# A change to a kernel

A Trainium2 kernel in raw Bass. Each change is traced through the code before it is run; then its result is given, and at the end why.

## The inputs

From the reference program:

~~~python
kernel_name = 'mk_adj_preln_d2_adj_128_f04f2d'
~~~

The reference program's inputs, by name, type and shape:

~~~text
x: float32 [8192, 128]
adj: float32 [8192, 8192]
L0_gnn_W: float32 [128, 128]
L0_gnn_b: float32 [128]
L0_gnn_a_s: float32 [128, 1]
L0_gnn_a_r: float32 [128, 1]
L1_gnn_weight: float32 [128, 128]
L1_gnn_bias: float32 [128]
~~~

## The kernel

This version passes the check below. Parts that the changes do not touch are left out, as marked.

~~~python
# ... lines 1 to 3 stand in the diff
F32, BF16 = mybir.dt.float32, mybir.dt.bfloat16
I32, U32, U16 = mybir.dt.int32, mybir.dt.uint32, mybir.dt.uint16
ALU, ACT, AX = mybir.AluOpType, mybir.ActivationFunctionType, mybir.AxisListType
P = 128
N = 8192
D = 128
T = N // P
WORDS = 1024
PLANES = N // WORDS
BLOCKS = WORDS // P
BANK = 512
VSCALE = 4096.0
BATCH = 4
BATCHES = T // BATCH
EPS = 1e-5
ALPHA = 0.2
MASKED = -9e15
LOWEST = -3.4028234663852886e38
GROUPS = [(12, 16, 24), (1, 11, 48), (28, 20, 24), (48, 16, 16)]
NG = len(GROUPS)
MOST = max(n for _, n, _ in GROUPS)
CLASSES = [min(512 // n, 46) for _, n, _ in GROUPS]
SLOTS = [[22, 12, 11, 10, 9, 9, 8, 7, 7, 7, 6, 6, 5, 5, 4, 3],
# ... lines 27 to 29 left out
RANKED = [(g, i, k) for g in range(4) for i, k in enumerate(SLOTS[g])]
NR = len(RANKED)
FIRST = [sum(n for _, n, _ in GROUPS[:g]) for g in range(NG)]
STREAM = [t for a, n, _ in GROUPS for t in range(a, a + n)] + [0]
TAKEN = {t: 48 if t < 3 else 40 if t < 5 else 32 if t < 12 else 24 if t < 47 else 16 for t in range(1, T)}
WIDTH = {t: TAKEN[t] if t < 40 else 16 for t in range(1, T)}
FULL = {t: WIDTH[t] if TAKEN[t] > WIDTH[t] else WIDTH[t] - 1 for t in range(1, T)}
LISTS = D + D
S, RS, OWN, OFF, LEN, ROW, ROW1, OWN1, LIST = range(9)
# ... lines 39 to 41 left out
DENSE_FROM = 27
# ... lines 43 to 45 left out
HUB_CLASSES = [(0, 1, 14), (1, 2, 10), (2, 4, 8), (4, 10, 6), (10, 25, 4), (25, 66, 3), (66, 128, 2)]
HUB_TILES = 3
HUB_ROUNDS = [18, 8, 7, 6, 6, 5, 5, 5]
HUB_LIST = 8 * sum(HUB_ROUNDS)
# ... lines 50 to 52 left out
CHUNKS = 4
ENDS = [sum(n for _, n, _ in GROUPS[:g + 1]) - 1 for g in range(4)]
LOADS = [15, 22, 40, 56]
RECORDS = 12
RESULTS = 8
def ring_plan(slots, size):
    first, at = [], 0
# ... lines 60 to 84 left out
A_AT, A_LEFT = ring_plan(A_SLOTS, RING)
A_COUNT = gather_counts(A_SLOTS)
Y_SLOTS = A_SLOTS[DENSE_FROM:]
Y_AT, Y_LEFT = ring_plan(Y_SLOTS, RING)
# ... lines 89 to 91 left out
TOP = P // len(GROUPS)
OVER = 10
C_SLOTS = [WIDE[g] if i == 0 else k for g, i, k in RANKED]
C_SLOTS[HUB_AT:HUB_AT] = [SEG] * HUB_TILES
NC = len(C_SLOTS)
C_AT, C_LEFT = best_plan(C_SLOTS, [RING, SIDE])
# ... lines 98 to 120 left out
def ranked_tile(n):
    return n if n < HUB_AT else n - HUB_TILES
# ... lines 123 to 125 left out
HOT = 6
# ... lines 127 to 155 left out
def build(nc, x, adj, W0, b0, a_s, a_r, W1, b1, out):
    ctx = ExitStack()
    with ctx:
# ... lines 159 to 162 left out
        def sem(name):
            return ctx.enter_context(nc.semaphore(name))
# ... lines 165 to 172 left out
        segments = nc.dram_tensor("segments", [HUB_TILES * P, SEG], U32).ap()
# ... lines 174 to 178 left out
        xs = ring_flat[:, 0:N].rearrange("p (t d) -> p t d", d=D)
# ... lines 180 to 182 left out
        hub_in = [wbuf[:, i * WORDS:(i + 1) * WORDS] for i in range(2)]
        rec_all = [sb(f"rec_all{i}", [P, max(n * (LISTS + LIST + w) for _, n, w in GROUPS[i::2])]) for i in range(2)]
        rec = [rec_all[g % 2][:, 0:n * (LISTS + LIST + w)].rearrange("p (n c) -> p n c", n=n)
               for g, (_, n, w) in enumerate(GROUPS)]
        rec_u = [r.bitcast(U32) for r in rec]
        srec = [sb(f"srec{g}", [P, n, LIST + w]) for g, (_, n, w) in enumerate(GROUPS)]
# ... lines 189 to 191 left out
        y_save = rec_all[0][:, 0:(NR - DENSE_FROM) * D].rearrange("p (m d) -> p m d", d=D)
# ... lines 193 to 200 left out
        x1_in, own_in = ([a_buf[:, 0, (HOT + i) * WORDS + j * BANK:(HOT + i) * WORDS + (j + 1) * BANK].rearrange(
            "p (u d) -> p u d", d=D) for j in range(2)] for i in range(2))
        hub_max = a_buf[:, 1, 0:HUB_CLASSES[0][2] * D].rearrange("p (s d) -> p s d", d=D)
        hub_out = a_buf[:, 1, HUB_CLASSES[0][2] * D:(HUB_CLASSES[0][2] + 1) * D]
        hub_iota_i = a_buf[:, 1, 2 * WORDS:3 * WORDS].bitcast(I32)
        hub_iota = a_buf[:, 1, 3 * WORDS:4 * WORDS]
        hub_list = a_buf[:, 1, 4 * WORDS:4 * WORDS + HUB_LIST]
# ... lines 208 to 228 left out
        bit_mask = sb("bit_mask", [P, PLANES], I32)
        bit_node = sb("bit_node", [P, PLANES])
        class_no = sb("class_no", [P, max(CLASSES)])
        zeros = sb("zeros", [P, BANK])
        ones_row = sb("ones_row", [P, P])
        row_no = sb("row_no", [P, T], I32)
        label = sb("label", [P, T])
# ... lines 236 to 245 left out
        b1_rep = sb("b1_rep", [P, D])
        stats = sb("stats", [P, PLANES, 6])
        mv = sb("mv", [P, T, 2])
        eps_col = sb("eps_col", [P, 1])
        log_var = sb("log_var", [P, T])
        rstd = sb("rstd", [P, T])
        shift = sb("shift", [P, T])
# ... lines 253 to 255 left out
        rs_col = sb("rs_col", [P, T, 2])
# ... lines 257 to 261 left out
        V = sb("V", [P, WORDS])
        words = sb("words", [P, 48])
        words_i = sb("words_i", [P, 48], I32)
# ... lines 265 to 268 left out
        with_own = sb("with_own", [P, T])
        without = sb("without", [P, T])
        own = sb("own", [P, T])
        degree = sb("degree", [P, T])
        flags = sb("flags", [P, 2 * T])
# ... lines 274 to 277 left out
        one_hot = sb("one_hot", [P, BANK], BF16)
        rank_f = sb("rank_f", [P, MOST])
        rank = sb("rank", [P, 4, MOST], U32)
        e_sc = [sb(f"e_sc{i}", [P, 49]) for i in range(2)]
        prob = [sb(f"prob{i}", [P, 49]) for i in range(2)]
        m_neg = [sb(f"m_neg{i}", [P, 1]) for i in range(2)]
        l_sum = sb("l_sum", [P, BATCH])
        l_inv = sb("l_inv", [P, 1])
        t_stats = sb("t_stats", [P, 6])
        x_sum = sb("x_sum", [P, BATCH])
# ... lines 288 to 294 left out
        hub_x, hub_n, hub_nT, hub_y = sb("hub_x", [P, D]), w0_sb, w0_rhs[:, 0:D], b0_rep
# ... lines 296 to 299 left out
        hub_over = sb("hub_over", [P, PLANES])
        hub_step = sb("hub_step", [P, 1])
# ... lines 302 to 305 left out
        psH = [ps(f"psH{i}", [P, BANK]) for i in range(2)]
# ... lines 307 to 310 left out
        none_col, own_col = log_var, shift
# ... lines 312 to 314 left out
        over_top = stage[0][0:TOP, :, 0:D]
        turned_out = hT
        columns = [h[:].rearrange("p u d -> p (u d)") for h in hn]
        s_xin, s_w, s_b1, s_c0, s_c1, s_c2, s_const, s_waug, s_waug_sb, s_held, s_constants = (
            sem(n) for n in ("s_xin", "s_w", "s_b1", "s_c0", "s_c1", "s_c2", "s_const", "s_waug", "s_waug_sb", "s_held",
                             "s_constants"))
        s_a = [sem(f"s_a{i}") for i in range(2)]
        s_packed, s_wcopy, s_fill, s_drained, s_wtr, s_wt = (
            sem(n) for n in ("s_packed", "s_wcopy", "s_fill", "s_drained", "s_wtr", "s_wt"))
        s_wst = [sem(f"s_wst{i}") for i in range(2)]
        s_var, s_log, s_scale, s_rstd, s_hn, s_tr, s_hT, s_mm, s_row = (
            sem(n) for n in ("s_var", "s_log", "s_scale", "s_rstd", "s_hn", "s_tr", "s_hT", "s_mm", "s_row"))
        s_tab = [sem(f"s_tab{i}") for i in range(2)]
        s_mean, s_meanrow, s_neutral, s_tabn = (sem(n) for n in ("s_mean", "s_meanrow", "s_neutral", "s_tabn"))
        s_onehot, s_counted, s_ranked, s_rec = (sem(n) for n in ("s_onehot", "s_counted", "s_ranked", "s_rec"))
        s_recin, s_srec = sem("s_recin"), sem("s_srec")
        s_rows = [sem(f"s_rows{i}") for i in range(BUFS)]
        s_tin = [sem(f"s_tin{i}") for i in range(RESULTS)]
        s_raw, s_shift, s_square = (sem(n) for n in ("s_raw", "s_shift", "s_square"))
        s_e, s_p, s_scaled, s_summed, s_att, s_tnorm, s_tlog, s_tscale, s_turned, s_copied, s_times, s_yrow = (
            sem(n) for n in ("s_e", "s_p", "s_scaled", "s_summed", "s_att", "s_tnorm", "s_tlog", "s_tscale", "s_turned",
                             "s_copied", "s_times", "s_yrow"))
        s_result = [sem(f"s_result{i}") for i in range(RESULTS)]
        s_yzero, s_ysum, s_ptable = (sem(n) for n in ("s_yzero", "s_ysum", "s_ptable"))
        s_yin = [sem(f"s_yin{i}") for i in range(2)]
        s_split = sem("s_split")
        s_pscat = sem("s_pscat")
        s_rT, s_rTsb, s_rrow = sem("s_rT"), sem("s_rTsb"), sem("s_rrow")
        s_hmax, s_hexp, s_hstep = ([sem(f"{n}{l}") for l in range(2)] for n in ("s_hmax", "s_hexp", "s_hstep"))
        s_hin, s_htr, s_hwt, s_hmm, s_hst = (
            [sem(f"{n}{l}") for l in range(3)] for n in ("s_hin", "s_htr", "s_hwt", "s_hmm", "s_hst"))
        s_hrow = [[sem(f"s_hrow{l}{i}") for i in range(2)] for l in range(3)]
# ... lines 347 to 354 stand in the diff
                                                                       "s_segin"))
        s_lowst, s_doubled = sem("s_lowst"), sem("s_doubled")
        s_overlist, s_overrows, s_overmax, s_overtop = (sem(n) for n in ("s_overlist", "s_overrows", "s_overmax", "s_overtop"))
        s_hot, s_turnedout, s_final = (sem(n) for n in ("s_hot", "s_turnedout", "s_final"))
        s_bankout = [sem(f"s_bankout{i}") for i in range(2)]
        s_best = sem("s_best")
        s_max, s_prefill, s_hubmax, s_hubout, s_hubdone = (
            sem(n) for n in ("s_max", "s_prefill", "s_hubmax", "s_hubout", "s_hubdone"))
        s_gin, s_gfree, s_gout, s_gst = (sem(n) for n in ("s_gin", "s_gfree", "s_gout", "s_gst"))
        def y_stored(last):
# ... lines 365 to 370 left out
        def _(sp):
            def load_tile(n):
                for c in range(CHUNKS):
                    cols = slice(c * (N // CHUNKS), (c + 1) * (N // CHUNKS))
                    sp.dma_start(a_buf[:, n % 2, cols], adj[STREAM[n] * P:(STREAM[n] + 1) * P, cols]).then_inc(
# ... lines 376 to 409 left out
            sp.dma_start(a_buf[:, 0, :], r_row.to_broadcast([P, N])).then_inc(s_hin[0], 16)
            sp.wait_ge(s_constants, 1)
            sp.dma_start(y_table[1:P + 1, D:2 * D], zeros[:, 0:D]).then_inc(s_yzero, 16)
            sp.dma_start(y_table[0:1, :], zeros[0:1, 0:2 * D]).then_inc(s_yzero, 16)
# ... lines 414 to 432 left out
            for g, (_, _, w) in enumerate(GROUPS):
                many = min(OVER, w - WIDE[g])
                sp.dma_start(over_list[g * TOP:(g + 1) * TOP, 0:many],
                             records[g][0:TOP, LISTS + LIST + WIDE[g]:LISTS + LIST + WIDE[g] + many]).then_inc(s_overlist, 16)
            for i, b in enumerate(SPLIT_ORDER):
# ... lines 438 to 442 left out
                if i >= 2:
                    sp.wait_ge(s_split, i - 1)
                sp.dma_start(stage[i % 2][:, :, 0:D], y_table[b * BATCH * P + 1:(b + 1) * BATCH * P + 1, 0:D].rearrange(
# ... lines 446 to 452 stand in the diff
                    "(u p) d -> p u d", p=P), hT[c % 2][:]).then_inc(s_pst[c % 2], 16)
            sp.dma_start(p_table[0:1, :], lowest_row[:]).then_inc(s_lowst, 16)
            sp.wait_ge(s_bitsfree, DENSE_BATCHES * BLOCKS)
            for c in range(2):
                sp.dma_start(hub_in[c], adj[0:P, c * WORDS:(c + 1) * WORDS]).then_inc(s_hubin[c], 16)
# ... lines 458 to 460 left out
            sp.sem_inc(s_ptable, 1)
            sp.wait_ge(s_overmax, 2)
            for g in range(len(GROUPS)):
                sp.dma_start(over_top[:, g, :], over_max[g * TOP:(g + 1) * TOP, :]).then_inc(s_overtop, 16)
            for c in range(2, PLANES):
                sp.wait_ge(s_chunk, c - 1)
                sp.dma_start(hub_in[c % 2], adj[0:P, c * WORDS:(c + 1) * WORDS]).then_inc(s_hubin[c % 2], 16)
            sp.wait_ge(s_slots, 1)
            at = 0
            for a, b, n in HUB_CLASSES:
                rows = segments[at:at + (b - a) * n, :].rearrange("(r s) k -> r (s k)", s=n)
                sp.dma_start(rows, hub_slots[a:b, 0:n * SEG]).then_inc(s_segst, 16)
                at += (b - a) * n
            sp.dma_start(segments[at:HUB_TILES * P, :], zeros[0:HUB_TILES * P - at, 0:SEG].bitcast(U32)).then_inc(
# ... lines 475 to 477 left out
            for z in range(HUB_TILES):
                sp.wait_ge(s_max, HUB_AT + z + 1)
# ... lines 480 to 482 left out
            at = 0
# ... lines 484 to 487 left out
            sp.wait_ge(s_hubout, 1)
            sp.dma_start(out[0:P, :], hub_out).then_inc(s_hubdone, 16)
# ... lines 490 to 865 left out
        def _(pe):
# ... lines 867 to 942 left out
            def turn_rows(n):
# ... lines 944 to 947 left out
                for q in AT_STEP[n - 2]:
                    pe.wait_ge(s_tnorm, q + 1)
                    last = pe.transpose(psT[:, q % 2, :], hn[0][:, q % BATCH, :], ident[:])
                last.then_inc(s_turned, 1)
            def times_w1(n):
                pe.wait_ge(s_copied, TURNS[n] + 1)
                for q in AT_STEP[n - 2]:
                    last = pe.matmul(psT[:, 2 + q % 2, :], hT[0][:, q % BATCH, :], w1_sb[:], start=True, stop=True)
                last.then_inc(s_times, 1)
            def dense_transpose(l, t, c):
# ... lines 958 to 963 left out
                for j in range(BATCH):
                    at = (c * BATCH + j) * P
                    last = pe.transpose(psF[:, j * P:(j + 1) * P], a_buf[:, 0, at:at + P], ident[:])
                last.then_inc(s_htr[l], 1)
            def dense_sum(l, t, c):
                pe.wait_ge(s_hwt[l], t * BATCHES + (c + 1))
                pe.wait_ge(s_hrow[l][c % 2], (t * (BATCHES // 2) + (c // 2 + 1)) * 16)
                for j in range(BATCH):
                    last = pe.matmul(psV[0][:, 0:D], [hn[1], hT[1]][c % 2][:, j, :], stage[c % 2][:, j, 0:D],
# ... lines 973 to 1019 left out
            def transpose_p(c):
# ... lines 1021 to 1023 left out
                for j in range(BATCH):
                    last = pe.transpose(psT[:, j, :], hn[c % 2][:, j, :], ident[:])
                last.then_inc(s_ptr, 1)
            pe.wait_ge(s_yrow, len(TURNS))
            for c in range(DENSE_BATCHES):
                if c >= 2:
                    pe.wait_ge(s_relu, c - 1)
                for i, b in enumerate(BLOCK_ORDER):
# ... lines 1032 to 1034 left out
                    for k in range(PLANES):
                        at = (b * PLANES + k) * D
                        for part in range(3):
                            last = pe.matmul(psA[c % 2], y_part[part][:, at:at + D],
# ... lines 1039 to 1046 left out
            def turn_back(n):
# ... lines 1048 to 1050 left out
                for j, b in enumerate(banks):
# ... lines 1052 to 1056 left out
                    at = j % 2 * BANK
                    pe.matmul(psO[b % len(psO)][:, 0:width], results[:, n % RESULTS, :], hot[:, c % HOT, at:at + width],
                              start=(ranked_tile(n) == FIRST[g]), stop=(n == GROUP_LAST[g])).then_inc(s_turnedout, 1)
            def turn_rows_back(b):
                pe.wait_ge(s_copied, len(TURNS) + b + 1)
                if b >= 2:
                    pe.wait_ge(s_final, b - 1)
                for u in range(BANKS[b][2]):
                    last = pe.transpose(psN[b % 2][:, u * P:(u + 1) * P], columns[b % 2][:, u * P:(u + 1) * P], ident[:])
                last.then_inc(s_turned, 1)
            for n in range(NC):
                if segment_tile(n) is None:
                    turn_back(n)
                if n == HUB_AT:
                    pe.wait_ge(s_final, len([b for m in range(HUB_AT) for b in turns_behind(m)]))
# ... lines 1072 to 1076 left out
            with pe.If(general(pe) > 0):
# ... lines 1078 to 1084 left out
                with pe.Fori(0, T) as t:
                    for c in range(BATCHES):
                        dense_transpose(2, t, c)
                        if c > 0:
                            dense_sum(2, t, c - 1)
# ... lines 1090 to 1095 stand in the diff
            dve.memset(flags[:], 0.0)
            dve.memset(lowest_row[:], NONE)
            for q in range(NR):
                dve.memset(slot_no[:, q:q + 1], float(A_SLOTS[q]))
            dve.drain()
            for g, n in enumerate(WIDE):
                dve.memset(slot_no[:, FIRST[g]:FIRST[g] + 1], float(n))
            dve.drain()
            for g, n in enumerate(WIDE):
                dve.memset(slot_no[0:TOP, FIRST[g]:FIRST[g] + 1], float(min(SLOTS[g][0], n + OVER)))
            dve.memset(hub_cap[:], float(HUB_CLASSES[-1][2] * SEG))
            dve.sem_inc(s_gfree, 1)
# ... lines 1108 to 1132 left out
            dve.sem_inc(s_constants, 1)
# ... lines 1134 to 1144 left out
            dve.tensor_tensor(b0_rest[:], b0_rest[:], b0_bf[:, 1, :], ALU.subtract)
            for i in range(2):
                part = b0_parts[:, 0, i * (D + 2):(i + 1) * (D + 2)]
                dve.tensor_scalar(part, b0_bf[:, 0, :], ident[:, 0:1], None, ALU.mult)
                dve.drain()
                dve.scalar_tensor_tensor(part, b0_bf[:, 1, :], ident[:, 1:2], part, ALU.mult, ALU.add)
                dve.drain()
                dve.scalar_tensor_tensor(part, b0_rest[:], ident[:, 2:3], part, ALU.mult, ALU.add)
# ... lines 1153 to 1168 stand in the diff
                dve.drain()
                dve.tensor_scalar(h_mean[:], h_mean[:], 1.0 / N, None, ALU.mult)
                dve.drain().then_inc(s_mean, 1)
            def mean_row():
                dve.wait_ge(s_meanrow, 1)
                dve.tensor_copy(neutral[0:1, 0:D], psH[0][0:1, 0:D])
                dve.memset(neutral[0:1, D:D + 1], MASKED)
                dve.drain().then_inc(s_neutral, 1)
            def extract(n):
                t = STREAM[n]
                taken, w = TAKEN[t], WIDTH[t]
                g = [i for i, (a, m, _) in enumerate(GROUPS) if a <= t < a + m][0]
                src = psV[n % 2][:]
# ... lines 1182 to 1222 stand in the diff
                a, n, w = GROUPS[g]
                cols = slice(a, a + n)
                m = CLASSES[g]
# ... lines 1226 to 1243 stand in the diff
                dve.tensor_copy(rec_u[g][:, :, LISTS + ROW], row_no[:, cols])
                dve.tensor_copy(rec_u[g][:, :, LISTS + ROW1], label[:, cols])
                for value in sorted({FULL[t] for t in range(a, a + n)}):
                    ts = [t for t in range(a, a + n) if FULL[t] == value]
                    dve.tensor_scalar(flags[:, ts[0]:ts[-1] + 1], degree[:, ts[0]:ts[-1] + 1], float(value), None,
                                      ALU.is_ge)
                dve.drain()
# ... lines 1251 to 1276 stand in the diff
                if i == 0:
                    dve.wait_ge(s_srec, 16 * (g + 1))
                    dve.tensor_tensor(flags[:, T + q:T + q + n], srec[g][:, :, LEN], slot_no[:, q:q + n], ALU.is_gt)
                if q >= 2:
# ... lines 1281 to 1311 stand in the diff
                        dve.wait_ge(s_hin[0], 32)
                        dve.wait_ge(s_a[1], 16 * CHUNKS * (T // 2))
                    else:
                        dve.wait_ge(s_hin[1], (t + 1) * 48)
                r = a_buf[:, 0, c * WORDS:(c + 1) * WORDS]
                a = a_buf[:, 1, c * WORDS:(c + 1) * WORDS]
                s = rs_col[:, 0, 1:2] if l == 0 else rs_col[:, bass.ds(t, 1), 1]
                dve.tensor_scalar(V[:], r, s, None, ALU.add)
                dve.drain()
                dve.scalar_tensor_tensor(V[:], V[:], ALPHA, V[:], ALU.mult, ALU.max)
# ... lines 1322 to 1332 left out
            def dense_close(l, t):
# ... lines 1334 to 1344 left out
                dve.tensor_scalar(hub_shift[:], hub_mv[:, 0:1], -1.0, None, ALU.mult)
                dve.drain().then_inc(s_hstep[l], 1)
            def split_y(i):
                b = SPLIT_ORDER[i]
                if i == 0:
                    dve.wait_ge(s_hstep[0], 8)
                dve.wait_ge(s_yin[i % 2], 16 * (i // 2 + 1))
                product = stage[i % 2][:, :, 0:D]
# ... lines 1353 to 1366 stand in the diff
                c, b = n // BLOCKS, BLOCK_ORDER[n % BLOCKS]
                if n % BLOCKS == 0:
                    dve.wait_ge(s_wordsin[c % 2], 16 * (c // 2 + 1))
                if n == 1:
                    dve.wait_ge(s_rec, 16 * NR)
                if n >= 3:
                    dve.wait_ge(s_bitsfree, n - 2)
                for k in range(PLANES):
                    last = dve.tensor_scalar(
                        bit_rows[n % 3][:, k, :].bitcast(U16).rearrange("p (u n) -> p u n", n=P),
# ... lines 1377 to 1384 stand in the diff
                if n - 1 in ENDS:
                    rank_rows(ENDS.index(n - 1))
                if n < T - 1:
# ... lines 1388 to 1398 left out
                if n == STEP[-1]:
                    for g in range(2, NG):
                        lists = srec_u[g][:, :, LIST:]
# ... lines 1402 to 1423 left out
                    unpack(FIRST_BITS.index(splits))
            def sum_rows(m):
                k, at = Y_SLOTS[m], Y_AT[m]
# ... lines 1427 to 1439 stand in the diff
                    unpack(n)
                for s in LATER_SPLITS.get(n, ()):
# ... lines 1442 to 1444 left out
            for g in range(2, NG):
                lists = srec_u[g][:, :, LIST:]
                dve.tensor_scalar(lists, lists, 0.5, None, ALU.mult)
            dve.drain().then_inc(s_doubled, 1)
            dve.wait_ge(s_bitsfree, DENSE_BATCHES * BLOCKS)
            dve.wait_ge(s_iota, 1)
            dve.tensor_copy(hub_iota, hub_iota_i)
            for g, (a, n, _) in enumerate(GROUPS):
                for j in range(GROUP_HOTS[g]):
                    at = hot_column(g, 0, j)
                    end = hot_column(g, n - 1, j) + 1
                    dve.tensor_scalar(hot_row[:, at:end:GROUP_HOTS[g]], srec_u[g][:, :, ROW].bitcast(I32), 1.0,
                                      -float((a + j * OCTET) * P), ALU.mult, ALU.add)
            dve.drain().then_inc(s_constants, 1)
            dve.tensor_tensor(none_col[:, 1:T], degree[:, 1:T], own[:, 1:T], ALU.add)
            dve.tensor_scalar(own_col[:, 1:T], own[:, 1:T], 0.5, LOWEST, ALU.is_lt, ALU.mult)
            dve.drain()
            dve.tensor_scalar(none_col[:, 1:T], none_col[:, 1:T], 0.5, LOWEST, ALU.is_lt, ALU.mult)
            dve.drain()
            def hub_round(n):
                c = [i for i in range(PLANES) if sum(HUB_ROUNDS[:i]) <= n][-1]
# ... lines 1466 to 1500 stand in the diff
                dve.wait_ge(s_rows[n % BUFS], C_COUNT[n])
                if n >= RESULTS:
                    if segment_tile(n - RESULTS) is not None:
                        dve.wait_ge(s_best, 16 * HUB_TILES)
                    else:
                        g = RANKED[ranked_tile(n - RESULTS)][0]
                        dve.wait_ge(s_turnedout, turned(n - RESULTS, GROUP_BANKS[g]))
                top = segment_tile(n) is None and RANKED[ranked_tile(n)][1] == 0
                if segment_tile(n) is None and ranked_tile(n) >= DENSE_FROM:
# ... lines 1510 to 1526 stand in the diff
                dve.wait_ge(s_turned, len(TURNS) + b + 1)
                dve.wait_ge(s_yin[b % 2], bank_loads(b))
                if b >= 2:
                    dve.wait_ge(s_bankout[b % 2], 16 * (b // 2))
# ... lines 1531 to 1557 stand in the diff
                    c = HOTS.index((n, j))
                    width = min(WORDS, GROUPS[g][1] * P - j * WORDS)
                    if c >= HOT:
                        dve.wait_ge(s_turnedout, hot_used(c - HOT))
                    dve.tensor_scalar(hot[:, c % HOT, 0:width], hub_iota[:, 0:width],
                                      hot_row[:, hot_column(g, i, j):hot_column(g, i, j) + 1], None,
                                      ALU.is_equal).then_inc(s_hot, 1)
            dve.wait_ge(s_overrows, 16 * OVER)
            dve.tensor_reduce(over_max, over_rows.rearrange("p s d -> p d s"), AX.X, ALU.max)
# ... lines 1567 to 1637 left out
~~~

## The check

Each version is built for the chip and then run in the instruction-level simulator with its race detector on. The run must end, and the outputs must be finite and agree with the reference within bounds. A version can fail by a data race, a semaphore race, a deadlock, NaN or inf, wrong values, a read of memory that it has not written, or a refusal by the build. The simulator fills memory that was never written with NaN and refuses most reads of bytes that still belong to an earlier tile.

## Change 1, to the kernel above

~~~diff
--- before.py
+++ after.py
@@ -1,3 +1,4 @@
+import itertools
 from contextlib import ExitStack
 import concourse.bass as bass
 from concourse import mybir
@@ -347,8 +348,8 @@
         s_hp = sem("s_hp")
         s_flagin, s_flagmm, s_flag = (sem(n) for n in ("s_flagin", "s_flagmm", "s_flag"))
         s_wordsin = [sem(f"s_wordsin{i}") for i in range(2)]
-        s_unpacked, s_bits, s_bitsfree, s_relu, s_ptr, s_prow = (
-            sem(n) for n in ("s_unpacked", "s_bits", "s_bitsfree", "s_relu", "s_ptr", "s_prow"))
+        s_own, s_bits, s_bitsfree, s_relu, s_ptr, s_prow = (
+            sem(n) for n in ("s_own", "s_bits", "s_bitsfree", "s_relu", "s_ptr", "s_prow"))
         s_pst = [sem(f"s_pst{i}") for i in range(2)]
         s_hubin = [sem(f"s_hubin{i}") for i in range(2)]
         s_iota, s_chunk, s_slots, s_segst, s_segin = (sem(n) for n in ("s_iota", "s_chunk", "s_slots", "s_segst",
@@ -446,7 +447,7 @@
                     "(u p) d -> p u d", p=P)).then_inc(s_yin[i % 2], 16)
             for c in range(DENSE_BATCHES):
                 if c + 2 < DENSE_BATCHES:
-                    sp.wait_ge(s_unpacked, c + 1)
+                    sp.wait_ge(s_bits, (c + 1) * BLOCKS)
                     load_words(c + 2)
                 sp.wait_ge(s_prow, c + 1)
                 sp.dma_start(p_table[c * BATCH * P + 1:(c + 1) * BATCH * P + 1, :].rearrange(
@@ -1090,6 +1091,7 @@
                     dense_sum(2, t, BATCHES - 1)
         @block.vector
         def _(dve):
+            own_steps = itertools.count(1)
             dve.memset(eps_col[:], EPS)
             dve.memset(ones_bf[:], 1.0)
             dve.memset(zeros[:], 0.0)
@@ -1153,16 +1155,16 @@
             dve.drain().then_inc(s_waug_sb, 1)
             def statistics(n):
                 for j in range(8):
-                    dve.bn_stats(stats[:, j, :], xs[:, 8 * n + j, :])
-                dve.drain()
+                    last = dve.bn_stats(stats[:, j, :], xs[:, 8 * n + j, :])
+                last.then_inc(s_own, 1)
+                dve.wait_ge(s_own, next(own_steps))
                 for j in range(8):
-                    dve.bn_aggr(mv[:, 8 * n + j, :], stats[:, j, :])
-                dve.drain().then_inc(s_var, 1)
+                    last = dve.bn_aggr(mv[:, 8 * n + j, :], stats[:, j, :])
+                last.then_inc(s_var, 1)
             def shifts(n):
                 cols = slice(8 * n, 8 * n + 8)
                 dve.wait_ge(s_scale, n + 1)
-                dve.scalar_tensor_tensor(shift[:, cols], mv[:, cols, 0], -1.0, rstd[:, cols], ALU.mult, ALU.mult)
-                dve.drain().then_inc(s_rstd, 1)
+                dve.scalar_tensor_tensor(shift[:, cols], mv[:, cols, 0], -1.0, rstd[:, cols], ALU.mult, ALU.mult).then_inc(s_rstd, 1)
             def mean_column():
                 dve.wait_ge(s_hT, BATCHES)
                 dve.tensor_reduce(h_mean[:], h_sum[:], AX.X, ALU.add)
@@ -1182,41 +1184,42 @@
                 at = LISTS + LIST
                 found = rec[g][:, t - GROUPS[g][0], at:at + w]
                 dve.wait_ge(s_fill, n + 1)
-                dve.max(words[:, 0:8], src)
-                dve.drain()
+                dve.max(words[:, 0:8], src).then_inc(s_own, 1)
+                dve.wait_ge(s_own, next(own_steps))
                 dve.match_replace(V[:], words[:, 0:8], src, 0.0).then_inc(s_drained, 1)
-                dve.drain()
-                dve.max(words[:, 8:16], V[:])
-                dve.drain()
+                dve.wait_ge(s_drained, n + 1)
+                dve.max(words[:, 8:16], V[:]).then_inc(s_own, 1)
+                dve.wait_ge(s_own, next(own_steps))
                 for r in range(16, taken, 8):
-                    dve.match_replace(V[:], words[:, r - 8:r], V[:], 0.0)
-                    dve.drain()
-                    dve.max(words[:, r:r + 8], V[:])
-                    dve.drain()
-                dve.tensor_scalar(words_i[:, 0:taken], words[:, 0:taken], VSCALE, None, ALU.mult)
-                dve.drain()
+                    dve.match_replace(V[:], words[:, r - 8:r], V[:], 0.0).then_inc(s_own, 1)
+                    dve.wait_ge(s_own, next(own_steps))
+                    dve.max(words[:, r:r + 8], V[:]).then_inc(s_own, 1)
+                    dve.wait_ge(s_own, next(own_steps))
+                dve.tensor_scalar(words_i[:, 0:taken], words[:, 0:taken], VSCALE, None, ALU.mult).then_inc(s_own, 1)
+                dve.wait_ge(s_own, next(own_steps))
                 dve.tensor_scalar(words_no[:, 0:taken], words_i[:, 0:taken], 8191, None, ALU.bitwise_and)
                 wide = [P, taken, PLANES]
                 dve.tensor_tensor(bits[:, 0:taken, :], words_i[:, 0:taken].unsqueeze(2).to_broadcast(wide),
-                                  bit_mask[:].unsqueeze(1).to_broadcast(wide), ALU.bitwise_and)
-                dve.drain()
+                                  bit_mask[:].unsqueeze(1).to_broadcast(wide), ALU.bitwise_and).then_inc(s_own, 1)
+                dve.wait_ge(s_own, next(own_steps))
                 dve.tensor_tensor(node[:, 0:taken, :], words_no[:, 0:taken].unsqueeze(2).to_broadcast(wide),
-                                  bit_node[:].unsqueeze(1).to_broadcast(wide), ALU.add)
-                dve.drain()
+                                  bit_node[:].unsqueeze(1).to_broadcast(wide), ALU.add).then_inc(s_own, 1)
+                dve.wait_ge(s_own, next(own_steps))
                 flat = node[:, 0:taken, :].rearrange("p a b -> p (a b)")
                 dve.scalar_tensor_tensor(flat, bits[:, 0:taken, :].rearrange("p a b -> p (a b)"), 0.0, flat,
-                                         ALU.is_gt, ALU.mult, accum_out=with_own[:, t:t + 1])
-                dve.drain()
+                                         ALU.is_gt, ALU.mult, accum_out=with_own[:, t:t + 1]).then_inc(s_own, 1)
+                dve.wait_ge(s_own, next(own_steps))
                 dve.scalar_tensor_tensor(flat, flat, label[:, t:t + 1], flat, ALU.not_equal, ALU.mult,
-                                         accum_out=without[:, t:t + 1])
-                dve.drain()
-                dve.max(found[:, 0:8], flat)
-                dve.drain()
-                for r in range(8, w, 8):
-                    dve.match_replace(flat, found[:, r - 8:r], flat, 0.0)
-                    dve.drain()
-                    dve.max(found[:, r:r + 8], flat)
-                    dve.drain()
+                                         accum_out=without[:, t:t + 1]).then_inc(s_own, 1)
+                dve.wait_ge(s_own, next(own_steps))
+                for r in range(0, w, 8):
+                    if r > 0:
+                        dve.match_replace(flat, found[:, r - 8:r], flat, 0.0).then_inc(s_own, 1)
+                        dve.wait_ge(s_own, next(own_steps))
+                    last = dve.max(found[:, r:r + 8], flat)
+                    if r + 8 < w:
+                        last.then_inc(s_own, 1)
+                        dve.wait_ge(s_own, next(own_steps))
                 if w < GROUPS[g][2]:
                     dve.memset(rec[g][:, t - GROUPS[g][0], at + w:at + GROUPS[g][2]], 0.0)
             def classify(g):
@@ -1226,18 +1229,17 @@
                 lists = slice(LISTS + LIST, LISTS + LIST + w)
                 held = V[:, 0:n * w].rearrange("p (t k) -> p t k", k=w)
                 dve.drain()
-                dve.tensor_scalar(held, rec[g][:, :, lists], 0.0, None, ALU.is_gt)
-                dve.drain()
+                dve.tensor_scalar(held, rec[g][:, :, lists], 0.0, None, ALU.is_gt).then_inc(s_own, 1)
+                dve.wait_ge(s_own, next(own_steps))
                 dve.tensor_reduce(degree[:, cols], held, AX.X, ALU.add)
-                dve.tensor_copy(rec_u[g][:, :, lists], rec[g][:, :, lists])
-                dve.drain()
+                dve.tensor_copy(rec_u[g][:, :, lists], rec[g][:, :, lists]).then_inc(s_own, 1)
+                dve.wait_ge(s_own, next(own_steps))
                 dve.tensor_scalar(row_class[:, 0:n], degree[:, cols], float(m - 1), None, ALU.min)
-                dve.tensor_tensor(own[:, cols], with_own[:, cols], without[:, cols], ALU.subtract)
-                dve.drain()
+                dve.tensor_tensor(own[:, cols], with_own[:, cols], without[:, cols], ALU.subtract).then_inc(s_own, 1)
+                dve.wait_ge(s_own, next(own_steps))
                 dve.tensor_tensor(one_hot[:, 0:m * n].rearrange("p (c t) -> p c t", t=n),
                                   row_class[:, 0:n].unsqueeze(1).to_broadcast([P, m, n]),
-                                  class_no[:, max(CLASSES) - m:max(CLASSES)].unsqueeze(2).to_broadcast([P, m, n]), ALU.is_equal)
-                dve.drain().then_inc(s_onehot, 1)
+                                  class_no[:, max(CLASSES) - m:max(CLASSES)].unsqueeze(2).to_broadcast([P, m, n]), ALU.is_equal).then_inc(s_onehot, 1)
                 dve.tensor_scalar(rec[g][:, :, LISTS + OWN], own[:, cols], 0.5, None, ALU.is_gt)
                 dve.tensor_copy(rec[g][:, :, LISTS + S], rs_col[:, cols, 1])
                 dve.tensor_copy(rec[g][:, :, LISTS + LEN], degree[:, cols])
@@ -1251,26 +1253,25 @@
                 dve.tensor_scalar(rec[g][:, :, LISTS + RS], rec[g][:, :, LISTS + OWN], -1.0, -10.0 * MASKED, ALU.add,
                                   ALU.mult)
                 dve.tensor_scalar(rec[g][:, :, LISTS + OFF], rec[g][:, :, LISTS + OWN], -1.0, -LOWEST, ALU.add, ALU.mult)
-                dve.tensor_tensor(rec_u[g][:, :, LISTS + OWN1], rec[g][:, :, LISTS + OWN], label[:, cols], ALU.mult)
-                dve.drain()
-                dve.tensor_tensor(rec[g][:, :, LISTS + RS], rec[g][:, :, LISTS + RS], rs_col[:, cols, 0], ALU.add)
-                dve.drain()
+                dve.tensor_tensor(rec_u[g][:, :, LISTS + OWN1], rec[g][:, :, LISTS + OWN], label[:, cols], ALU.mult).then_inc(s_own, 1)
+                dve.wait_ge(s_own, next(own_steps))
+                dve.tensor_tensor(rec[g][:, :, LISTS + RS], rec[g][:, :, LISTS + RS], rs_col[:, cols, 0], ALU.add).then_inc(s_own, 1)
+                dve.wait_ge(s_own, next(own_steps))
             def rank_rows(g):
                 n = GROUPS[g][1]
                 m = CLASSES[g] * n
                 dve.wait_ge(s_counted, g + 1)
-                dve.tensor_tensor_scan(V[:, 0:m], zeros[:, 0:m], psH[1][:, 0:m], 0.0, ALU.add, ALU.add)
-                dve.drain()
-                dve.tensor_tensor(V[:, 0:m], V[:, 0:m], psH[1][:, 0:m], ALU.subtract)
-                dve.drain()
-                dve.tensor_tensor(V[:, 0:m], V[:, 0:m], psH[0][:, 0:m], ALU.add)
-                dve.drain()
-                dve.tensor_tensor(V[:, 0:m], V[:, 0:m], one_hot[:, 0:m], ALU.mult)
-                dve.drain()
-                dve.tensor_reduce(rank_f[:, 0:n], V[:, 0:m].rearrange("p (c t) -> p t c", t=n), AX.X, ALU.add)
-                dve.drain()
-                dve.tensor_copy(rank[:, g, 0:n], rank_f[:, 0:n])
-                dve.drain().then_inc(s_ranked, 1)
+                dve.tensor_tensor_scan(V[:, 0:m], zeros[:, 0:m], psH[1][:, 0:m], 0.0, ALU.add, ALU.add).then_inc(s_own, 1)
+                dve.wait_ge(s_own, next(own_steps))
+                dve.tensor_tensor(V[:, 0:m], V[:, 0:m], psH[1][:, 0:m], ALU.subtract).then_inc(s_own, 1)
+                dve.wait_ge(s_own, next(own_steps))
+                dve.tensor_tensor(V[:, 0:m], V[:, 0:m], psH[0][:, 0:m], ALU.add).then_inc(s_own, 1)
+                dve.wait_ge(s_own, next(own_steps))
+                dve.tensor_tensor(V[:, 0:m], V[:, 0:m], one_hot[:, 0:m], ALU.mult).then_inc(s_own, 1)
+                dve.wait_ge(s_own, next(own_steps))
+                dve.tensor_reduce(rank_f[:, 0:n], V[:, 0:m].rearrange("p (c t) -> p t c", t=n), AX.X, ALU.add).then_inc(s_own, 1)
+                dve.wait_ge(s_own, next(own_steps))
+                dve.tensor_copy(rank[:, g, 0:n], rank_f[:, 0:n]).then_inc(s_ranked, 1)
             def scores(q):
                 g, i, k = RANKED[q]
                 n = GROUPS[g][1]
@@ -1281,31 +1282,29 @@
                     dve.wait_ge(s_p, q - 1)
                 dve.wait_ge(s_raw, q + 1)
                 e = e_sc[q % 2][:, 0:k + 1]
-                dve.scalar_tensor_tensor(e, e, ALPHA, e, ALU.mult, ALU.max)
-                dve.drain()
-                dve.reduce_max(m_neg[q % 2][:], e, axis=AX.X, negate=True)
-                dve.drain().then_inc(s_e, 1)
+                dve.scalar_tensor_tensor(e, e, ALPHA, e, ALU.mult, ALU.max).then_inc(s_own, 1)
+                dve.wait_ge(s_own, next(own_steps))
+                dve.reduce_max(m_neg[q % 2][:], e, axis=AX.X, negate=True).then_inc(s_e, 1)
             def scale_rows(q):
                 k, at = A_SLOTS[q], A_AT[q]
                 rows, own_row = ring[:, at:at + k, 0:D], trec[:, q % RECORDS, 0:D]
                 dve.wait_ge(s_tin[q % RESULTS], 16 * (q // RESULTS + 1))
                 dve.wait_ge(s_p, q + 1)
                 dve.tensor_tensor(rows, rows, prob[q % 2][:, 0:k].unsqueeze(2).to_broadcast([P, k, D]), ALU.mult)
-                dve.tensor_scalar(own_row, own_row, prob[q % 2][:, k:k + 1], None, ALU.mult)
-                dve.drain().then_inc(s_scaled, 1)
+                dve.tensor_scalar(own_row, own_row, prob[q % 2][:, k:k + 1], None, ALU.mult).then_inc(s_scaled, 1)
             def over_slots(to, at, n, op):
                 rows = ring[:, at:at + n, 0:D] if at < RING else side[:, at - RING:at - RING + n, :]
-                dve.tensor_reduce(to, rows.rearrange("p s d -> p d s"), AX.X, op)
-                dve.drain()
+                return dve.tensor_reduce(to, rows.rearrange("p s d -> p d s"), AX.X, op)
             def close(q):
                 c = q % BATCH
                 row = trec[:, q % RECORDS, D:2 * D]
                 dve.wait_ge(s_summed, q + 1)
-                dve.reciprocal(l_inv[:], l_sum[:, c:c + 1])
-                dve.drain()
+                if q > 0:
+                    dve.wait_ge(s_att, q)
+                dve.reciprocal(l_inv[:], l_sum[:, c:c + 1]).then_inc(s_own, 1)
+                dve.wait_ge(s_own, next(own_steps))
                 dve.scalar_tensor_tensor(row, psH[q % 2][:, 0:D], l_inv[:, 0:1], row, ALU.mult, ALU.add,
-                                         accum_out=x_sum[:, c:c + 1])
-                dve.drain().then_inc(s_att, 1)
+                                         accum_out=x_sum[:, c:c + 1]).then_inc(s_att, 1)
             def dense_scores(l, t, c):
                 if c == 0:
                     if l == 0:
@@ -1353,14 +1352,13 @@
                 rest = V[:, 0:BANK].rearrange("p (j d) -> p j d", d=D)
                 hi, mid, lo = (y_part[j][:, b * BATCH * D:(b + 1) * BATCH * D].rearrange("p (j d) -> p j d", d=D)
                                for j in range(3))
-                dve.tensor_copy(hi, product)
-                dve.drain()
-                dve.tensor_tensor(rest, product, hi, ALU.subtract)
-                dve.drain()
-                dve.tensor_copy(mid, rest)
-                dve.drain()
-                dve.tensor_tensor(lo, rest, mid, ALU.subtract)
-                dve.drain().then_inc(s_split, 1)
+                dve.tensor_copy(hi, product).then_inc(s_own, 1)
+                dve.wait_ge(s_own, next(own_steps))
+                dve.tensor_tensor(rest, product, hi, ALU.subtract).then_inc(s_own, 1)
+                dve.wait_ge(s_own, next(own_steps))
+                dve.tensor_copy(mid, rest).then_inc(s_own, 1)
+                dve.wait_ge(s_own, next(own_steps))
+                dve.tensor_tensor(lo, rest, mid, ALU.subtract).then_inc(s_split, 1)
             dve.wait_ge(s_xin, 16)
             splits = 0
             def unpack(n):
@@ -1377,8 +1375,6 @@
                         words_in[c % 2][:, :, b * P:(b + 1) * P], 14 - k, 1 << 14,
                         ALU.logical_shift_left, ALU.bitwise_and)
                 last.then_inc(s_bits, 1)
-                if n % BLOCKS == BLOCKS - 1:
-                    dve.drain().then_inc(s_unpacked, 1)
             for n in range(LAST + 1):
                 if n < 8:
                     statistics(n)
@@ -1427,13 +1423,15 @@
                 g, i, _ = RANKED[DENSE_FROM + m]
                 row = squares[:]
                 dve.wait_ge(s_rows[m % BUFS], Y_COUNT[m])
-                over_slots(row, at, k, ALU.add)
-                dve.scalar_tensor_tensor(row, y_save[:, m, :], srec[g][:, i, OWN:OWN + 1], row, ALU.mult, ALU.add)
-                dve.drain()
-                dve.tensor_tensor(row, row, b1_rep[:], ALU.add)
-                dve.drain()
-                dve.tensor_scalar(y_save[:, m, :], row, 0.0, None, ALU.max)
-                dve.drain().then_inc(s_ysum, 1)
+                if m > 0:
+                    dve.wait_ge(s_ysum, m)
+                over_slots(row, at, k, ALU.add).then_inc(s_own, 1)
+                dve.wait_ge(s_own, next(own_steps))
+                dve.scalar_tensor_tensor(row, y_save[:, m, :], srec[g][:, i, OWN:OWN + 1], row, ALU.mult, ALU.add).then_inc(s_own, 1)
+                dve.wait_ge(s_own, next(own_steps))
+                dve.tensor_tensor(row, row, b1_rep[:], ALU.add).then_inc(s_own, 1)
+                dve.wait_ge(s_own, next(own_steps))
+                dve.tensor_scalar(y_save[:, m, :], row, 0.0, None, ALU.max).then_inc(s_ysum, 1)
             dve.wait_ge(s_b1, 32)
             for n in range(DENSE_BATCHES * BLOCKS):
                 if n >= len(FIRST_BITS):
@@ -1466,35 +1464,33 @@
                 r = n - sum(HUB_ROUNDS[:c])
                 if r == 0:
                     dve.wait_ge(s_hubin[c % 2], 16 * (c // 2 + 1))
-                    dve.scalar_tensor_tensor(V[:], hub_iota, float(c * WORDS + 1), hub_in[c % 2], ALU.add, ALU.mult)
-                    dve.drain().then_inc(s_chunk, 1)
+                    dve.scalar_tensor_tensor(V[:], hub_iota, float(c * WORDS + 1), hub_in[c % 2], ALU.add, ALU.mult).then_inc(s_chunk, 1)
+                    dve.wait_ge(s_chunk, c + 1)
                 best = hub_list[:, 8 * n:8 * n + 8]
-                dve.max(best, V[:])
-                dve.drain()
+                dve.max(best, V[:]).then_inc(s_own, 1)
+                dve.wait_ge(s_own, next(own_steps))
                 if r < HUB_ROUNDS[c] - 1:
-                    dve.match_replace(V[:], best, V[:], 0.0)
-                    dve.drain()
+                    dve.match_replace(V[:], best, V[:], 0.0).then_inc(s_own, 1)
+                    dve.wait_ge(s_own, next(own_steps))
                 else:
                     dve.tensor_scalar(hub_over[:, c:c + 1], best[:, 7:8], 0.0, None, ALU.is_gt)
             def hub_pick(n):
                 best = hub_keep[:, 8 * n:8 * n + 8]
-                dve.max(best, hub_list)
-                dve.drain()
+                dve.max(best, hub_list).then_inc(s_own, 1)
+                dve.wait_ge(s_own, next(own_steps))
                 if n < HUB_KEEP // 8 - 1:
-                    dve.match_replace(hub_list, best, hub_list, 0.0)
-                    dve.drain()
+                    dve.match_replace(hub_list, best, hub_list, 0.0).then_inc(s_own, 1)
+                    dve.wait_ge(s_own, next(own_steps))
                 else:
                     dve.tensor_copy(hub_slots, hub_keep)
                     dve.tensor_scalar(hub_list[:, 0:HUB_KEEP], hub_keep, 0.0, 0.0, ALU.is_gt, ALU.add,
-                                      accum_out=hub_step[:, 0:1])
-                    dve.drain()
+                                      accum_out=hub_step[:, 0:1]).then_inc(s_own, 1)
+                    dve.wait_ge(s_own, next(own_steps))
                     dve.tensor_tensor(flags[:, 0:1], hub_step[:], hub_cap[:], ALU.is_gt)
-                    dve.reduce_max(flags[:, 2 * T - 1:2 * T], hub_over[:], axis=AX.X)
-                    dve.drain().then_inc(s_slots, 1)
+                    dve.reduce_max(flags[:, 2 * T - 1:2 * T], hub_over[:], axis=AX.X).then_inc(s_slots, 1)
             def join_top(row, g):
                 dve.wait_ge(s_overtop, 16 * len(GROUPS))
-                dve.tensor_tensor(row[0:TOP, :], row[0:TOP, :], over_top[:, g, :], ALU.max)
-                dve.drain()
+                return dve.tensor_tensor(row[0:TOP, :], row[0:TOP, :], over_top[:, g, :], ALU.max)
             def best_of(n):
                 k, at = C_SLOTS[n], C_AT[n]
                 result = results[:, n % RESULTS, :]
@@ -1510,17 +1506,20 @@
                     row = squares[:]
                     q = ranked_tile(n)
                     g, i, _ = RANKED[q]
-                    over_slots(row, at, k, ALU.max)
+                    dve.wait_ge(s_max, n)
+                    over_slots(row, at, k, ALU.max).then_inc(s_own, 1)
+                    dve.wait_ge(s_own, next(own_steps))
                     if top:
-                        join_top(row, g)
+                        join_top(row, g).then_inc(s_own, 1)
+                        dve.wait_ge(s_own, next(own_steps))
                     dve.scalar_tensor_tensor(result, y_save[:, q - DENSE_FROM, :], srec[g][:, i, OFF:OFF + 1], row,
-                                             ALU.add, ALU.max)
-                    dve.drain().then_inc(s_max, 1)
+                                             ALU.add, ALU.max).then_inc(s_max, 1)
+                elif top:
+                    over_slots(result, at, k, ALU.max).then_inc(s_own, 1)
+                    dve.wait_ge(s_own, next(own_steps))
+                    join_top(result, RANKED[ranked_tile(n)][0]).then_inc(s_max, 1)
                 else:
-                    over_slots(result, at, k, ALU.max)
-                    if top:
-                        join_top(result, RANKED[ranked_tile(n)][0])
-                    dve.sem_inc(s_max, 1)
+                    over_slots(result, at, k, ALU.max).then_inc(s_max, 1)
             def final(b):
                 g, t, u = BANKS[b]
                 to, psum = turned_out[b % 2], psN[b % 2]
@@ -1531,27 +1530,27 @@
                 for j in range(u):
                     best = psum[:, j * D:(j + 1) * D]
                     if g < 2:
-                        dve.scalar_tensor_tensor(to[:, j, :], own_in[b % 2][:, j, :], own_col[:, t + j:t + j + 1], best,
-                                                 ALU.add, ALU.max)
+                        last = dve.scalar_tensor_tensor(to[:, j, :], own_in[b % 2][:, j, :],
+                                                        own_col[:, t + j:t + j + 1], best, ALU.add, ALU.max)
                 if g < 2:
-                    dve.drain()
+                    last.then_inc(s_own, 1)
+                    dve.wait_ge(s_own, next(own_steps))
                 for j in range(u):
                     best = to[:, j, :] if g < 2 else psum[:, j * D:(j + 1) * D]
-                    dve.scalar_tensor_tensor(to[:, j, :], best, none_col[:, t + j:t + j + 1], x1_in[b % 2][:, j, :],
-                                             ALU.add, ALU.add)
-                dve.drain().then_inc(s_final, 1)
+                    last = dve.scalar_tensor_tensor(to[:, j, :], best, none_col[:, t + j:t + j + 1],
+                                                    x1_in[b % 2][:, j, :], ALU.add, ALU.add)
+                last.then_inc(s_final, 1)
             def hub_close():
                 dve.wait_ge(s_hubmax, 16 * len(HUB_CLASSES))
                 m = HUB_CLASSES[0][2]
                 while m > 1:
                     h = m // 2
-                    dve.tensor_tensor(hub_max[:, 0:h, :], hub_max[:, 0:h, :], hub_max[:, m - h:m, :], ALU.max)
-                    dve.drain()
+                    dve.tensor_tensor(hub_max[:, 0:h, :], hub_max[:, 0:h, :], hub_max[:, m - h:m, :], ALU.max).then_inc(s_own, 1)
+                    dve.wait_ge(s_own, next(own_steps))
                     m -= h
-                dve.tensor_scalar(hub_step[:], hub_step[:], 0.5, LOWEST, ALU.is_lt, ALU.mult)
-                dve.drain()
-                dve.scalar_tensor_tensor(hub_out, hub_max[:, 0, :], hub_step[:, 0:1], hub_x[:], ALU.add, ALU.add)
-                dve.drain().then_inc(s_hubout, 1)
+                dve.tensor_scalar(hub_step[:], hub_step[:], 0.5, LOWEST, ALU.is_lt, ALU.mult).then_inc(s_own, 1)
+                dve.wait_ge(s_own, next(own_steps))
+                dve.scalar_tensor_tensor(hub_out, hub_max[:, 0, :], hub_step[:, 0:1], hub_x[:], ALU.add, ALU.add).then_inc(s_hubout, 1)
             def hot_tile(n):
                 g, i, _ = RANKED[ranked_tile(n)]
                 for j in range(GROUP_HOTS[g]):
~~~

### Trace

1. Hunks in order.
 - An `itertools` import.
 - Name `s_unpacked` becomes `s_own`.
 - SP's reload wait moves to `s_bits`.
 - `own_steps` is created.
 - `statistics`/`shifts`: stats, mv, shift, `s_var`, `s_rstd`.
 - `extract`: words, V, words_i, bits, node, found, `s_drained`.
 - `classify` and `rank_rows`: V, degree, one_hot, rec, psH, rank, `s_onehot`, `s_ranked`.
 - `scores`, `scale_rows`, `over_slots`, `close`: e_sc, m_neg, ring, trec, l_inv, `s_e`, `s_scaled`, `s_att`.
 - `split_y`: V and y_part, `s_split`.
 - `unpack` loses its drain.
 - `sum_rows`: squares, y_save, `s_ysum`.
 - `hub_round`, `hub_pick`, `join_top`, `best_of`, `final`, `hub_close`: V, hub_list, flags, results, turned_out, `s_chunk`, `s_slots`, `s_max`, `s_final`, `s_hubout`.

2. The general device. A drain is replaced by `.then_inc(s_own, 1)` on the last instruction and `dve.wait_ge(s_own, next(own_steps))`. The PSUM page of the Trainium skill states that VectorE's queue is strict FIFO and that an increment attached to an engine instruction fires on its completion. So an increment on the last of several instructions also covers those before it, and a read-after-write gets a semaphore, which the VectorE page names as a cure. Every printed `s_own` increment is on VectorE and is paired with one `next`. Value k can only be met by the k-th increment, so no different increments can meet one wait.

3. Can the Python counter be traced once but executed many times, inside a runtime loop? The functions indexed by a register are the dense ones: `dense_scores` uses `bass.ds(t, 1)` and keeps `dve.drain()`; the printed tail of `dense_close` keeps it too. Most converted functions index Python lists (`STREAM[n]`, `RANKED[q]`, `SPLIT_ORDER[i]`), which need Python integers, and `statistics(n)` is called in the Python loop `for n in range(LAST + 1)`. Closed.

4. SP reload. `unpack(n)` puts `last.then_inc(s_bits, 1)` on the eighth plane's instruction. BLOCKS = 8. For c = 0 SP waits for 8, reached after n = 7, the last reader of `words_in[0]`; `load_words(2)` then refills it. For c = 1 the wait is 16, after n = 15. The removed inc came on the same n. FIFO completion covers the seven earlier planes. No printed wait on `s_unpacked` remains; other uses of the name would be in lines left out.

5. `statistics`. Eight `bn_stats`, one increment, a wait, then eight `bn_aggr` with `s_var` on the last. The next call's `bn_stats` overwrites `stats[:, j, :]` that `bn_aggr` reads. Is that ordered? The call sits in the loop `for n in range(LAST + 1)`, whose `if n < T - 1` body is partly left out; `extract(n)` has one trip per tile and many `s_own` waits on later instructions, each implying that `bn_aggr` finished. The exact placement is not printed, but in-order execution on one queue also keeps the old read ahead of the new write. `shifts` reads mv after `s_scale >= n + 1`, and `s_rstd` fires on its only instruction.

6. `extract`, first trip n = 0: STREAM[0] = 12, taken = 24, w = 24. `max` to words 0:8, wait 2. `match_replace` writes V and raises `s_drained` to 1; wait for 1. At n = 30 the wait is 31, still one increment per call. `max` 8:16, waited; r = 16 does replace and max, each waited. words_i is waited before words_no and bits; the increment on bits covers words_no. node waited; the two accumulating instructions waited. Found loop: r = 0 max with increment (8 < 24), r = 8 replace and max, r = 16 replace and max with no increment. For taken = 16, `range(16, 16, 8)` is empty and V holds no unfinished reader.

7. What follows that unincremented final max, and the memset? The next `extract` writes only words before its first wait, which covers the read of flat. `classify` retains its opening `dve.drain()`, which covers found and the padding before `held` reads rec. Closed by that line.

8. `classify`. held waited; `tensor_reduce` and the in-place copy to `rec_u` share one increment, and the copy does not touch V. `row_class` and own share one, covered before one_hot. `s_onehot` fires at one_hot's completion. The middle `dve.drain()` stays, so OWN is visible before RS, OFF and OWN1; RS is waited before its in-place addition, and the final wait closes rec before `rank_rows` can raise `s_ranked`.

9. `rank_rows`. Six dependent steps, five waits, the last raising `s_ranked`. psH readers precede it in FIFO order, so PE may refill on `s_ranked`. The rank_f reuse lies a whole group later.

10. `scores`, `scale_rows`. e is waited before `reduce_max`; `s_e` follows it. `s_scaled` rides on the own-row multiply, behind the rows multiply. m_neg reuse at q + 2 passes `s_p >= q + 1`.

11. `close`. l_inv is one column reused every q. Without a drain the next reciprocal could overtake the reader; the new `dve.wait_ge(s_att, q)` for q = 1 needs the increment of close(0), for q = 40 the fortieth. Each call adds exactly one, before the later wait on the same queue, so no cycle. `x_sum` is the accumulator output; `s_att` rides on the instruction that produces it, and the same form serves with_own in step 6.

12. `split_y`. hi, rest, mid waited in turn; lo raises `s_split` without a wait. Does the next call overwrite rest in V too soon? It first runs the hi copy and waits for `s_own`, behind lo. Stage reuse on `s_split` comes after both readers of product.

13. `over_slots` now returns an instruction and has no drain. Every printed caller attaches an increment: `sum_rows`, and three arms of `best_of`. `sum_rows` m = 1 waits `s_ysum >= 1`, the previous call's end, before rewriting squares. In `best_of` the count must be n at entry: the dense, top and plain arms each raise `s_max` once, segment tiles taking the plain arm, so after n calls it is n. Dense tiles start at ranked 27, so n > 0. `join_top` follows a waited reduce in both forms.

14. Hub. `s_chunk >= c + 1` comes from V's producer; for c = 7 eight increments exist. `hub_list` is stable before `hub_pick`. The last pick waits for hub_step before the flags compare; `s_slots` follows hub_slots' copy. `hub_close`: m = 14, 7, 4, 2, 1, each in-place maximum waited, source m-h:m disjoint from 0:h; hub_step waited.

15. `final`. For g < 2 the first loop's last instruction is waited before `to` is re-read; u is at least one, so `last` exists. The second loop's last raises `s_final`, behind every read of psN, own_in and x1_in.

16. The riskiest accesses are the reuses of `l_inv` and `squares`; `dve.wait_ge(s_att, q)`, `dve.wait_ge(s_ysum, m)` and `dve.wait_ge(s_max, n)` close them. Residual risk lies in lines left out that leaned on a trailing drain. No printed fault stands, so the forecast is a pass.

Verdict before the run: it passes the check (chance of passing: 87 in 100).

### Result

The version passed the check. It also gave the right result on a Trainium2 chip.

## Why change 1 passed

A near version failed with a data race:

~~~text
RaceCondition: Single-core race (core 0)
WRITE(l_inv) without proper synchronization with prior op READ(l_inv) which is DVE instruction #711, but this WRITE is only synchronized with DVE instructions through #710.
[cut]
~~~

From that version to this one:

~~~diff
--- before.py
+++ after.py
@@ -1300,4 +1300,6 @@
                 row = trec[:, q % RECORDS, D:2 * D]
                 dve.wait_ge(s_summed, q + 1)
+                if q > 0:
+                    dve.wait_ge(s_att, q)
                 dve.reciprocal(l_inv[:], l_sum[:, c:c + 1]).then_inc(s_own, 1)
                 dve.wait_ge(s_own, next(own_steps))
@@ -1422,4 +1424,6 @@
                 row = squares[:]
                 dve.wait_ge(s_rows[m % BUFS], Y_COUNT[m])
+                if m > 0:
+                    dve.wait_ge(s_ysum, m)
                 over_slots(row, at, k, ALU.add).then_inc(s_own, 1)
                 dve.wait_ge(s_own, next(own_steps))
@@ -1503,4 +1507,5 @@
                     q = ranked_tile(n)
                     g, i, _ = RANKED[q]
+                    dve.wait_ge(s_max, n)
                     over_slots(row, at, k, ALU.max).then_inc(s_own, 1)
                     dve.wait_ge(s_own, next(own_steps))
~~~

The easiest place to break is a one-buffer scratch whose last reader lost its drain. In `close`, `l_inv` is written by `dve.reciprocal` and read by the following `scalar_tensor_tensor`; formerly `dve.drain().then_inc(s_att, 1)` ended the call. Now the reader itself raises `s_att`, and the `s_own` wait covers only the reciprocal. Before the next reciprocal the near version's `close` had only `dve.wait_ge(s_summed, q + 1)`, which did not cover that reader, and its message says the WRITE of `l_inv` is synchronized only through #710 while the prior READ is #711. Likely #711 is the previous call's `scalar_tensor_tensor` and #710 its reciprocal. `dve.wait_ge(s_att, q)` needs q completed calls, so it covers that reader.

The same shape stands at `squares`: `dve.wait_ge(s_ysum, m)` precedes its rewrite in `sum_rows`, and `dve.wait_ge(s_max, n)` in `best_of`; no message names that buffer. Each arm of `best_of` raises `s_max` once, so n is reachable.

The deciding rule comes from the message: the checker wants a write ordered behind a prior read even when both are on VectorE; a wait or an explicit drain that covers that read does it. The Trainium skill's VectorE page warns of stale same-engine read-after-write and names a semaphore as one cure; for write-after-read it names no such need. The chip run of this version was right; the near version on a chip is not run.

The trace in hindsight. The forecast was right. Step 11 decided it, with step 13 for `squares`. Step 5 contains a false support: "in-order execution on one queue also keeps the old read ahead of the new write". For the check that does not suffice: the near version's `l_inv` pair was on one queue and was reported. What can cover `stats` is a completed wait on later instructions, such as those of `extract`; that placement rests partly on left-out lines. Step 11's "could overtake the reader" is unproved: the message says only that the order is not synchronized. The counts recheck: six operations and five `s_own` waits in `rank_rows`, eight `s_chunk` increments, and 14, 7, 4, 2, 1 in `hub_close`. The pass settles the residual doubt about left-out lines for the checker.

To carry over. When a trailing drain becomes an increment on the last reader of a reused scratch buffer, check that the next write to it is preceded by a wait that this reader's completion must meet, or by an explicit drain, even when both are on VectorE.
